# A change to a kernel

A Trainium2 kernel in Tile. Each change is traced through the code before it is run; then its result is given, and at the end why.

## The kernel

This version passes the check below.

~~~python
from contextlib import ExitStack
import concourse.bass as bass
import concourse.tile as tile
from concourse import mybir
from concourse.masks import make_identity
from concourse._compat import with_exitstack
F32 = mybir.dt.float32
BF16 = mybir.dt.bfloat16
AF = mybir.ActivationFunctionType
ALU = mybir.AluOpType
PSUM = bass.MemoryType.PSUM
DRAM = bass.MemoryType.DRAM
P = 128
L = 512
NEG = -3.0e38
OFF = -1.0e30
EXP_LN = "natural_log_exp_and_others"
class InOrder:
    def __init__(self, tc, engine):
        self.tc, self.engine = tc, engine
    def __getattr__(self, name):
        f = getattr(self.engine, name)
        return lambda *args, **kw: self.tc.keep_in_program_order(f(*args, **kw))
def bc(ap, shape):
    return ap.to_broadcast(list(shape))
@with_exitstack
def conv_attn_hybrid(ctx: ExitStack, tc: tile.TileContext, x, w_in, conv_w, conv_b, w_xproj, w_dt, b_dt,
                     a_log, d_param, w_out, w_kv, q_proj, gate_w, gate_b, weight1, weight2, out):
    nc = tc.nc
    NB, C, HH, WW = x.shape
    T = HH * WW
    NBLK = T // L
    NCH = T // P
    DI = w_in.shape[1] // 2
    NH2 = DI // P
    R, N = w_dt.shape[0], a_log.shape[1]
    NX = R + 2 * N
    KC = conv_w.shape[1]
    HD = q_proj.shape[0]
    E = gate_w.shape[0]
    HID = weight1.shape[2]
    NHB = HID // P
    O = weight2.shape[2]
    GC = C // 32
    assert C == P and O == P and NH2 == 2 and T % L == 0 and 2 * E == P and NB % 2 == 0
    x_f = x.rearrange("b c h w -> b c (h w)")
    out_f = out.rearrange("b c h w -> b c (h w)")
    dram = ctx.enter_context(tc.tile_pool(name="dram", bufs=1, space=DRAM))
    t2_d = dram.tile([NB, C, T], F32, name="t2_d")
    g_d = dram.tile([NB // 2, P, T], F32, name="g_d")
    const = ctx.enter_context(tc.tile_pool(name="const", bufs=1))
    ident = const.tile([P, P], F32, name="ident")
    make_identity(nc, ident)
    ones = const.tile([P, P], F32, name="ones")
    nc.gpsimd.memset(ones, 1.0)
    mean_w = const.tile([P, P], F32, name="mean_w")
    nc.gpsimd.memset(mean_w, 1.0 / C)
    eps = const.tile([P, 1], F32, name="eps")
    nc.gpsimd.memset(eps, 1e-5)
    def chunk_mean(ps, src, blk):
        m = ps.tile([P, L], F32, tag="ps", name="mean_ps")
        nc.tensor.matmul(m, mean_w, src[:, bass.ts(blk, L)], start=True, stop=True)
        return m
    def token_rstd(act, ps, acc, pool, src):
        var = acc.tile([P, L], F32, tag="acc", name="var_ps")
        for blk in range(NBLK):
            m = chunk_mean(ps, src, blk)
            cen = pool.tile([P, L], F32, tag="cen", name="cen_s")
            nc.vector.tensor_tensor(cen, src[:, bass.ts(blk, L)], m, ALU.subtract)
            act(cen, cen, AF.Square)
            for c in range(L // P):
                k = blk * (L // P) + c
                nc.tensor.matmul(var[:, k : k + 1], cen[:, bass.ts(c, P)], mean_w[:, 0:1], start=True, stop=True)
        rstd = pool.tile([P, NCH], F32, tag="rstd", name="rstd")
        act(rstd, var[:, :NCH], AF.Sqrt, bias=eps)
        nc.vector.reciprocal(rstd, rstd)
        return rstd
    def layer_norm(ps, pool, dst, src, rstd, blk):
        m = chunk_mean(ps, src, blk)
        nc.vector.tensor_tensor(dst, src[:, bass.ts(blk, L)], m, ALU.subtract)
        diag = pool.tile([P, L // P, P], F32, tag="diag", name="diag")
        for c in range(L // P):
            k = blk * (L // P) + c
            nc.gpsimd.tensor_scalar(diag[:, c, :], ident, rstd[:, k : k + 1], None, ALU.mult)
        r = ps.tile([P, L], F32, tag="ps", name="rstd_ps")
        nc.tensor.matmul(r, ones, diag.rearrange("p c t -> p (c t)"), start=True, stop=True)
        nc.vector.tensor_tensor(dst, dst, r, ALU.mult)
    with ExitStack() as st:
        wp = st.enter_context(tc.tile_pool(name="wp", bufs=1))
        ps = st.enter_context(tc.tile_pool(name="ps", bufs=3, space=PSUM))
        acc = st.enter_context(tc.tile_pool(name="acc", bufs=1, space=PSUM))
        yps = st.enter_context(tc.tile_pool(name="yps", bufs=1, space=PSUM))
        bps = st.enter_context(tc.tile_pool(name="bps", bufs=1, space=PSUM))
        PE, DVE, ACT, POOL = (InOrder(tc, e) for e in (nc.tensor, nc.vector, nc.scalar, nc.gpsimd))
        cmat = wp.tile([P, P], F32, name="cmat")
        nc.vector.tensor_tensor(cmat, ident, mean_w, ALU.subtract)
        identb = wp.tile([P, P], BF16, name="identb")
        nc.vector.tensor_copy(identb, ident)
        maskb = wp.tile([P, P], BF16, name="maskb")
        gmat = wp.tile([P, P], F32, name="gmat")
        nc.gpsimd.memset(gmat, 1.0 / GC)
        gm3 = gmat.rearrange("p (g j) -> p g j", j=GC)
        nc.gpsimd.affine_select(out=gm3, in_=gm3, compare_op=ALU.is_ge, fill=0.0, base=0,
                                pattern=[[-GC, P // GC], [0, GC]], channel_multiplier=1)
        nc.gpsimd.affine_select(out=gm3, in_=gm3, compare_op=ALU.is_ge, fill=0.0, base=GC - 1,
                                pattern=[[GC, P // GC], [0, GC]], channel_multiplier=-1)
        wc = wp.tile([P, KC, DI], F32, name="wc")
        wz = wp.tile([P, DI], F32, name="wz")
        wx = wp.tile([P, NH2, NX], F32, name="wx")
        wdt = wp.tile([R, DI], F32, name="wdt")
        wo = wp.tile([P, NH2, C], F32, name="wo")
        a_neg = wp.tile([P, NH2, N], F32, name="a_neg")
        cb = wp.tile([P, NH2], F32, name="cb")
        bdt = wp.tile([P, NH2], F32, name="bdt")
        dpar = wp.tile([P, NH2], F32, name="dpar")
        wk = wp.tile([P, HD, P], F32, name="wk")
        wv = wp.tile([P, HD, P], F32, name="wv")
        q1 = wp.tile([P, 4, 2, 32], F32, name="q1")
        e1 = wp.tile([P, L // P * 4, 2, 32], F32, name="e1")
        lh = wp.tile([P, L], F32, name="lh")
        rh = wp.tile([P, L // P, 4, P], F32, name="rh")
        carry = wp.tile([P, L // P, P], F32, name="carry")
        negc = wp.tile([P, 1], F32, name="negc")
        nc.vector.memset(negc, NEG)
        nc.vector.memset(q1, 0.0)
        nc.vector.memset(e1, 0.0)
        nc.vector.memset(carry, 0.0)
        nc.vector.memset(lh, -1.0)
        for x in range(4):
            nc.vector.tensor_copy(rh[:, :, x, :], bc(ident[:, x : x + 1].unsqueeze(2), [P, L // P, P]))
        for x in range(4):
            nc.vector.tensor_copy(rh[64:, :, x, :], bc(ident[64:, 64 + x : 65 + x].unsqueeze(2), [64, L // P, P]))
        nc.sync.dma_start(wz, w_in[:, DI:])
        nc.sync.dma_start(wx, w_xproj.rearrange("(a p) j -> p a j", p=P))
        nc.sync.dma_start(wdt, w_dt)
        nc.sync.dma_start(wo, w_out.rearrange("(a p) j -> p a j", p=P))
        nc.sync.dma_start(a_neg, a_log.rearrange("(a p) n -> p a n", p=P))
        with nc.allow_non_contiguous_dma(reason="three small vectors"):
            nc.sync.dma_start(cb, conv_b.rearrange("(a p) -> p a", p=P))
            nc.sync.dma_start(bdt, b_dt.rearrange("(a p) -> p a", p=P))
            nc.sync.dma_start(dpar, d_param.rearrange("(a p) -> p a", p=P))
        nc.scalar.activation(a_neg, a_neg, AF.Exp)
        nc.vector.tensor_scalar(a_neg, a_neg, -1.0, None, ALU.mult)
        with tc.tile_pool(name="prep", bufs=1) as prep:
            mask = prep.tile([P, P], F32, name="mask")
            nc.gpsimd.memset(mask, 0.0)
            nc.gpsimd.affine_select(out=mask, in_=mask, compare_op=ALU.is_ge, fill=OFF, base=0,
                                    pattern=[[1, P]], channel_multiplier=-1)
            nc.vector.tensor_copy(maskb, mask)
            wxs = prep.tile([P, DI], F32, name="wxs")
            nc.sync.dma_start(wxs, w_in[:, :DI])
            cw = prep.tile([P, DI, KC], F32, name="cw")
            nc.sync.dma_start(cw, conv_w.partition_broadcast(P))
            for k in range(KC):
                nc.vector.tensor_tensor(wc[:, k, :], wxs, cw[:, :, k], ALU.mult)
            qn = prep.tile([HD, P], F32, name="qn")
            nc.sync.dma_start(qn, q_proj)
            qt_ps = ps.tile([P, L], F32, tag="ps", name="qt_ps")
            nc.tensor.transpose(qt_ps[:, :HD], qn, ident[:HD, :HD])
            for g in range(2):
                nc.vector.tensor_copy(q1[:, :, g, g], qt_ps[:, 4 * g : 4 * g + 4])
            kvn = prep.tile([P, HD, 2, C], F32, name="kvn")
            nc.sync.dma_start(kvn, w_kv.rearrange("(h d two) c -> d h two c", h=HD, two=2))
            for j, dst in ((0, wk), (1, wv)):
                for g in range(HD // 4):
                    tp = ps.tile([P, 4, P], F32, tag="ps", name="kvt_ps")
                    for h in range(4):
                        nc.tensor.transpose(tp[:, h, :], kvn[:, 4 * g + h, j, :], ident)
                    nc.vector.tensor_copy(dst[:, bass.ts(g, 4), :], tp)
        xp = st.enter_context(tc.tile_pool(name="xp", bufs=2))
        xbp = st.enter_context(tc.tile_pool(name="xbp", bufs=2))
        xsp = st.enter_context(tc.tile_pool(name="xsp", bufs=1))
        mp = st.enter_context(tc.tile_pool(name="mp", bufs=2))
        m1 = st.enter_context(tc.tile_pool(name="m1", bufs=1))
        dap = st.enter_context(tc.tile_pool(name="dap", bufs=8))
        hp_ = st.enter_context(tc.tile_pool(name="hp", bufs=2))
        bcp = st.enter_context(tc.tile_pool(name="bcp", bufs=4))
        tmp = st.enter_context(tc.tile_pool(name="tmp", bufs=5))
        vp_ = st.enter_context(tc.tile_pool(name="vp", bufs=L // P))
        a1 = st.enter_context(tc.tile_pool(name="a1", bufs=1))
        stp = st.enter_context(tc.tile_pool(name="stp", bufs=2))
        bcd = st.enter_context(tc.tile_pool(name="bcd", bufs=3, space=DRAM))
        NK = NB * NBLK
        blocks, gn, res, att = {}, {}, {}, {}
        def load_exp():
            tc.keep_in_program_order(nc.scalar.preload_act_table_set(EXP_LN))
        def softplus(out_, in_, bias):
            ACT.activation(out_, in_, AF.Exp, bias=bias); ACT.activation(out_, out_, AF.Ln, bias=1.0)
        def bank(name):
            return ps.tile([P, L], F32, tag="ps", name=name)
        def short(name):
            return tmp.tile([P, L], F32, tag="tmp", name=name)
        def gn_load(b, i):
            if i == 0:
                gn[b] = dict(stats=stp.tile([P, NBLK, 6], F32, tag="stats", name="stats"))
            t = xsp.tile([P, L], F32, tag="xs", name="xs")
            nc.sync.dma_start(t, x_f[b, :, bass.ts(i, L)])
            gn[b]["t"] = t
        def gn_stats(b, i):
            DVE.bn_stats(gn[b]["stats"][:, i, :], gn[b]["t"])
        def gn_end(b):
            mv = stp.tile([P, 2], F32, tag="mv", name="mv")
            DVE.bn_aggr(mv, gn[b]["stats"].rearrange("p a b -> p (a b)"))
            gp = bank("gn_ps")
            PE.matmul(gp[:, 0:1], gmat, mv[:, 0:1], start=True, stop=True)
            gs = stp.tile([P, 4], F32, tag="gs", name="gs")
            DVE.tensor_copy(gs[:, 0:1], gp[:, 0:1])
            DVE.tensor_tensor(gs[:, 1:2], mv[:, 0:1], gs[:, 0:1], ALU.subtract)
            DVE.tensor_tensor(gs[:, 1:2], gs[:, 1:2], gs[:, 1:2], ALU.mult)
            DVE.tensor_tensor(gs[:, 1:2], gs[:, 1:2], mv[:, 1:2], ALU.add)
            gp2 = bank("gn_ps2")
            PE.matmul(gp2[:, 0:1], gmat, gs[:, 1:2], start=True, stop=True)
            ACT.activation(gs[:, 2:3], gp2[:, 0:1], AF.Ln, bias=eps)
            ACT.activation(gs[:, 3:4], gs[:, 2:3], AF.Exp, scale=-0.5)
            DVE.tensor_scalar(gs[:, 1:2], gs[:, 0:1], gs[:, 3:4], -1.0, ALU.mult, ALU.mult)
            gn[b]["gs"] = gs
        def load_block(k):
            b, i = divmod(k, NBLK)
            t = xbp.tile([P, KC - 1 + L], F32, tag="xb", name="xb")
            if i == 0:
                POOL.memset(t[:, : KC - 1], 0.0)
                nc.sync.dma_start(t[:, KC - 1 :], x_f[b, :, :L])
            else:
                nc.sync.dma_start(t, x_f[b, :, i * L - (KC - 1) : (i + 1) * L])
            blocks[k] = dict(k=k, b=b, i=i, xb=t)
        def norm_block(k):
            w = blocks[k]
            t, gs = w["xb"], gn[w["b"]]["gs"]
            t = t[:, KC - 1 :] if w["i"] == 0 else t
            ACT.activation(t, t, AF.Identity, bias=gs[:, 1:2], scale=gs[:, 3:4])
        def conv(k, a):
            w = blocks[k]
            pt = w[f"xs{a}"] = bank("xs_ps")
            for t in range(KC):
                PE.matmul(pt, wc[:, t, bass.ts(a, P)], w["xb"][:, t : t + L], start=(t == 0), stop=(t == KC - 1))
        def conv_silu(k):
            w = blocks[k]
            xc = w["xc"] = mp.tile([P, NH2, L], F32, tag="xc", name="xc")
            for a in range(NH2):
                ACT.activation(xc[:, a, :], w[f"xs{a}"], AF.Silu, bias=cb[:, a : a + 1])
        def gate_silu(k):
            w = blocks[k]
            z = w["z"] = m1.tile([P, NH2, L], F32, tag="z", name="z")
            for a in range(NH2):
                pt = bank("z_ps")
                PE.matmul(pt, wz[:, bass.ts(a, P)], w["xb"][:, KC - 1 :], start=True, stop=True)
                ACT.activation(z[:, a, :], pt, AF.Silu)
        def xproj(k):
            w = blocks[k]
            pt = bank("dbl_ps")
            for a in range(NH2):
                PE.matmul(pt[:NX, :], wx[:, a, :], w["xc"][:, a, :], start=(a == 0), stop=(a == NH2 - 1))
            dbl = w["dbl"] = m1.tile([NX, L], F32, tag="dbl", name="dbl")
            ACT.copy(dbl, pt[:NX, :])
            bcs = w["bcs"] = bcd.tile([2 * N, L], F32, tag="bcs", name="bcs")
            nc.sync.dma_start(bcs, dbl[R:, :])
        def delta(k):
            w = blocks[k]
            d = w["delta"] = mp.tile([P, NH2, L], F32, tag="delta", name="delta")
            for a in range(NH2):
                pt = bank("dt_ps")
                PE.matmul(pt, wdt[:, bass.ts(a, P)], w["dbl"][:R, :], start=True, stop=True)
                softplus(d[:, a, :], pt, bdt[:, a : a + 1])
        def delta_x(k):
            w = blocks[k]
            du = w["du"] = m1.tile([P, NH2, L], F32, tag="du", name="du")
            DVE.tensor_tensor(du, w["delta"], w["xc"], ALU.mult)
        def skip(k):
            xc = blocks[k]["xc"]
            for a in range(NH2):
                ACT.activation(xc[:, a, :], xc[:, a, :], AF.Copy, scale=dpar[:, a : a + 1])
        def load_bc(k, n):
            w = blocks[k]
            t = w["bc", n] = bcp.tile([P, 2, L], F32, tag="bc", name="bct")
            nc.sync.dma_start(t, w["bcs"][n : n + N + 1 : N, :].partition_broadcast(P))
        def decay(k, n):
            w = blocks[k]
            da = w["da", n] = dap.tile([P, NH2, L], F32, tag="da", name="da")
            for a in range(NH2):
                ACT.activation(da[:, a, :], w["delta"][:, a, :], AF.Exp, scale=a_neg[:, a, n : n + 1])
        def scan(k, n):
            w = blocks[k]
            b, i = w["b"], w["i"]
            if n == 0 and i == 0:
                gn[b]["state"] = stp.tile([P, N, NH2], F32, tag="state", name="state")
            bt, da = w.pop(("bc", n)), w["da", n]
            bx = bps.tile([P, NH2, L], F32, tag="bx", name="bx")
            DVE.tensor_tensor(bx, w["du"], bc(bt[:, 0:1, :], [P, NH2, L]), ALU.mult)
            h = w["h", n] = hp_.tile([P, NH2, L], F32, tag="h", name="h")
            for a in range(NH2):
                DVE.tensor_tensor_scan(h[:, a, :], da[:, a, :], bx[:, a, :],
                                       0.0 if i == 0 else gn[b]["state"][:, n, a : a + 1], ALU.mult, ALU.add)
            POOL.tensor_tensor(da, h, bc(bt[:, 1:2, :], [P, NH2, L]), ALU.mult)
        def keep_state(k, n):
            w = blocks[k]
            h = w.pop(("h", n))
            if w["i"] < NBLK - 1:
                ACT.copy(gn[w["b"]]["state"][:, n, :], h[:, :, L - 1])
        def add_y(k, n):
            w = blocks[k]
            if n < 0:
                w["y"] = yps.tile([P, L // P, DI], F32, tag="y", name="y_ps")
                src = w["xc"]
            else:
                src = w.pop(("da", n))
            for c in range(L // P):
                for a in range(NH2):
                    PE.matmul(w["y"][:, c, bass.ts(a, P)], src[:, a, bass.ts(c, P)], ident,
                              start=(n < 0 and c % 2 == 0 and a == 0), stop=(n == N - 1),
                              is_transpose=True, skip_group_check=True)
        def take_y(k):
            w = blocks[k]
            yt = w["yt"] = m1.tile([P, L // P, DI], F32, tag="yt", name="yt")
            for c in range(0, L // P, 2):
                ACT.copy(yt[:, c : c + 2, :], w["y"][:, c : c + 2, :])
        def turn_y(k):
            w = blocks[k]
            for a in range(NH2):
                yb = w[f"yb{a}"] = bank("yb_ps")
                for c in range(L // P):
                    PE.transpose(yb[:, bass.ts(c, P)], w["yt"][:, c, bass.ts(a, P)], ident)
        def gate(k):
            w = blocks[k]
            for a in range(NH2):
                DVE.tensor_tensor(w["z"][:, a, :], w[f"yb{a}"], w["z"][:, a, :], ALU.mult)
        def out_proj(k):
            w = blocks[k]
            w["o"] = bank("o_ps")
            for a in range(NH2):
                PE.matmul(w["o"], wo[:, a, :], w["z"][:, a, :], start=(a == 0), stop=(a == NH2 - 1))
        def load_residual(b):
            res[b] = xp.tile([P, T], F32, tag="xt", name="xt")
            nc.sync.dma_start(res[b], x_f[b])
        def residual(k):
            w = blocks.pop(k)
            J = L // HH
            xv = res[w["b"]].rearrange("p (i j) -> p j i", j=WW)[:, w["i"] * J : (w["i"] + 1) * J, :]
            DVE.tensor_tensor(xv, xv, w["o"].rearrange("p (j i) -> p j i", j=J), ALU.add)
        def where(m):
            b, i = divmod(m, NBLK)
            return b, i, res[b][:, bass.ts(i, L)]
        def ln_center(m):
            b, i, xs = where(m)
            s = att[m] = dict(cen=bank("cen_ps"))
            PE.matmul(s["cen"], cmat, xs, start=True, stop=True)
            s["sq"] = short("sq")
            ACT.activation(s["sq"], s["cen"], AF.Square)
        def ln_scale(m):
            s = att[m]
            var = bank("var_ps")
            PE.matmul(var, mean_w, s.pop("sq"), start=True, stop=True)
            s["rstd"] = short("rstd")
            ACT.activation(s["rstd"], var, AF.Ln, bias=eps)
            ACT.activation(s["rstd"], s["rstd"], AF.Exp, scale=-0.5)
        def ln_apply(m):
            s = att[m]
            s["xn"] = a1.tile([P, L], F32, tag="xn", name="xn", bufs=2)
            DVE.tensor_tensor(s["xn"], s.pop("cen"), s.pop("rstd"), ALU.mult)
        def key(m, h):
            s = att[m]
            kp = bank("k_ps")
            PE.matmul(kp, wk[:, h, :], s["xn"], start=True, stop=True)
            s["kt", h] = short("kt")
            ACT.activation(s["kt", h], kp, AF.Silu)
        def score(m, g):
            s = att[m]
            if g == 0:
                s["s"] = acc.tile([P, L], F32, tag="acc", name="s_ps")
            for j in range(4):
                PE.matmul(s["s"][32 * j : 32 * j + 32, :], q1[:, j, g, :], s.pop(("kt", 4 * g + j)),
                          start=(g == 0), stop=(g == 1))
        def score_max(m):
            b, i = divmod(m, NBLK)
            s = att[m]
            if i == 0:
                gn[b]["mx"] = stp.tile([P, 1], F32, tag="mx0", name="mx0")
                gn[b]["den"] = stp.tile([P, 1], F32, tag="den0", name="den0")
            s["le"] = a1.tile([P, L], F32, tag="le", name="le")
            mx = s["mx"] = a1.tile([P, L], F32, tag="mx", name="mx")
            DVE.tensor_tensor_scan(mx, bc(negc, [P, L]), s["s"], NEG if i == 0 else gn[b]["mx"], ALU.max, ALU.max)
            DVE.tensor_copy(gn[b]["mx"], mx[:, L - 1 : L])
            DVE.tensor_tensor(s["le"], s["s"], mx, ALU.subtract)
            for u in range(2):
                for q in range(2):
                    r = 64 * u + 32 * q
                    nc.sync.dma_start(lh[64 * u + 2 * q : 64 * u + 2 * q + 2, :], s["le"][r : r + 2, :])
        def score_exp(m):
            s = att[m]
            s["e"] = a1.tile([P, L], F32, tag="e", name="e")
            ACT.activation(s["e"], s.pop("le"), AF.Exp)
        def score_sum(m):
            b, i = divmod(m, NBLK)
            s = att[m]
            DVE.tensor_tensor_scan(s["mx"], bc(ones[:, 0:1], [P, L]), s["e"], 0.0 if i == 0 else gn[b]["den"],
                                   ALU.mult, ALU.add)
            DVE.tensor_copy(gn[b]["den"], s["mx"][:, L - 1 : L])
            et = bank("et_ps")
            for c in range(L // P):
                PE.transpose(et[:, bass.ts(c, P)], s["e"][:, bass.ts(c, P)], ident)
            etv = et.rearrange("p (n q) -> p n q", q=32)[:, :, 0:2]
            ACT.copy(e1.rearrange("p n g q -> p n (g q)")[:, :, 0::33], etv)
        def score_log(m):
            s = att[m]
            ACT.activation(s["mx"], s["mx"], AF.Ln)
            for u in range(2):
                for q in range(2):
                    r = 64 * u + 32 * q
                    for g in range(2):
                        nc.sync.dma_start(rh[64 * u + 4 : 64 * u + 5, :, 2 * q + g, :], s["mx"][r + g : r + g + 1, :])
            ACT.activation(s["e"], s.pop("mx"), AF.Exp, scale=-1.0)
        def value(m, c, g):
            s = att[m]
            if g == 0:
                s["v", c] = vp_.tile([P, HD, P], F32, tag="v", name="v")
            hs = bass.ts(g, 4)
            vp = ps.tile([P, 4, P], F32, tag="ps", name="v_ps")
            PE.matmul(vp.rearrange("p h d -> p (h d)"), s["xn"][:, bass.ts(c, P)],
                      wv[:, hs, :].rearrange("p h d -> p (h d)"), start=True, stop=True)
            ACT.activation(s["v", c][:, hs, :], vp, AF.Silu)
        def weights(m, c):
            s = att[m]
            wm = s["wm", c] = a1.tile([P, 2, 2, 2, P], F32, tag="wm", name="wm", bufs=2)
            for u in range(2):
                rows = slice(64 * u, 64 * u + 5)
                rp = bank("w_ps")
                PE.matmul(rp, identb, bc(maskb.unsqueeze(1), [P, 4, P]), start=True, stop=False)
                PE.matmul(rp, lh[rows, bass.ts(c, P)], rh[rows, c].rearrange("p x t -> p (x t)"),
                          start=False, stop=True)
                ACT.activation(wm[:, u].rearrange("p q g t -> p (q g t)"), rp, AF.Exp)
        def attend(m, c):
            s = att[m]
            if c == 0:
                s["o"] = acc.tile([P, L], F32, tag="acc", name="ao_ps")
            cols, v, wm = bass.ts(c, P), s.pop(("v", c)), s.pop(("wm", c))
            for h in range(HD):
                g, j = divmod(h, 4)
                PE.matmul(s["o"][:, cols], v[:, h, :], wm[:, j // 2, j % 2, g, :], start=(c == 0 and h == 0),
                          stop=(h == HD - 1), skip_group_check=True)
            cp = s["cp", c] = bank("carry_ps")
            for g in range(2):
                for j in range(4):
                    PE.matmul(cp[32 * j : 32 * j + 32, :P], e1[:, 4 * c + j, g, :], v[:, 4 * g + j, :],
                              start=(g == 0), stop=(g == 1))
        def carry_on(m, c):
            s = att[m]
            cp = s.pop(("cp", c))
            if m % NBLK == 0 and c == 0:
                DVE.tensor_copy(carry[:, 0, :], cp[:, :P])
            else:
                DVE.tensor_tensor(carry[:, c, :], carry[:, (c - 1) % 4, :], cp[:, :P], ALU.add)
        def attend_before(m, c):
            s = att[m]
            if m % NBLK or c:
                PE.matmul(s["o"][:, bass.ts(c, P)], carry[:, (c - 1) % 4, :], s["e"][:, bass.ts(c, P)], start=False,
                          stop=True, skip_group_check=True)
        def finish(m):
            b, i, xs = where(m)
            s = att.pop(m)
            DVE.scalar_tensor_tensor(xs, s["o"], 1.0 / HD, xs, ALU.mult, ALU.add)
            nc.sync.dma_start(t2_d[b, :, bass.ts(i, L)], xs)
        LAG = NBLK + 1
        LEAD = 5
        order = [(k, n) for k in range(NK) for n in range(N)]
        made = 0
        def decays(k, n, count):
            nonlocal made
            for _ in range(count):
                if made < len(order) and made <= k * N + n + LEAD and order[made][0] in blocks \
                        and "delta" in blocks[order[made][0]]:
                    decay(*order[made])
                    made += 1
        for i in range(NBLK):
            gn_load(0, i)
            gn_stats(0, i)
        gn_load(1, 0)
        gn_stats(1, 0)
        load_exp()
        gn_end(0)
        load_block(0)
        norm_block(0)
        conv(0, 0)
        conv(0, 1)
        conv_silu(0)
        xproj(0)
        delta(0)
        delta_x(0)
        load_exp()
        for n in range(4):
            load_bc(0, n)
        decays(0, 0, 5)
        for k in range(NK + LAG + 1):
            b, i = divmod(k, NBLK)
            cur = k if k < NK else None
            prev = k - 1 if 0 <= k - 1 < NK else None
            nxt = k + 1 if k + 1 < NK else None
            m = k - LAG if LAG <= k < NK + LAG else None
            mp_ = k - LAG - 1 if k > LAG else None
            mn = k - LAG + 1 if 0 <= k - LAG + 1 < NK else None
            stat = divmod(k + 1 + NBLK, NBLK)
            stat = stat if stat[0] < NB else None
            def slot(n):
                if n == 0:
                    if mp_ is not None:
                        attend(mp_, 3)
                        attend_before(mp_, 2)
                    if prev is not None:
                        add_y(prev, N - 2)
                    if m is not None:
                        key(m, 0), key(m, 1), key(m, 2)
                    if mp_ is not None:
                        carry_on(mp_, 2)
                if n == 1:
                    if mp_ is not None:
                        attend_before(mp_, 3)
                    if prev is not None:
                        add_y(prev, N - 1)
                    if m is not None:
                        key(m, 3), key(m, 4)
                    if mp_ is not None:
                        carry_on(mp_, 3)
                        finish(mp_)
                    if m is not None:
                        score(m, 0)
                    if nxt is not None:
                        norm_block(nxt)
                    if cur is not None:
                        skip(cur)
                    if prev is not None:
                        take_y(prev)
                if n == 2:
                    if m is not None:
                        key(m, 5), key(m, 6), key(m, 7)
                    if prev is not None:
                        turn_y(prev)
                    if cur is not None:
                        add_y(cur, -1)
                if n == 3:
                    load_exp()
                    if m is not None:
                        score(m, 1)
                        score_max(m)
                    if prev is not None:
                        gate(prev)
                if n == 4:
                    if prev is not None:
                        out_proj(prev)
                    if m is not None:
                        score_exp(m)
                    if nxt is not None:
                        conv(nxt, 0)
                if n == 5:
                    if prev is not None:
                        residual(prev)
                    if m is not None:
                        score_sum(m)
                    if nxt is not None:
                        conv(nxt, 1)
                if n == 6 and m is not None:
                    score_log(m)
                if n == 7:
                    if nxt is not None:
                        conv_silu(nxt)
                    if cur is not None:
                        gate_silu(cur)
                    if nxt is not None:
                        xproj(nxt)
                if 7 <= n <= 9 and m is not None:
                    for x in ((0, 1), (2, 3, 4), (5, 6, 7))[n - 7]:
                        value(m, x // 2, x % 2)
                if n == 9 and nxt is not None:
                    delta(nxt)
                if n == 10:
                    load_exp()
                    if mn is not None:
                        ln_center(mn)
                if n == 11 and mn is not None:
                    ln_scale(mn)
                if m is not None:
                    if 11 <= n <= 14:
                        weights(m, n - 11)
                    if n >= 12:
                        c = n - 12
                        if c < 3:
                            attend(m, c)
                        if c == 1:
                            attend_before(m, 0)
                            carry_on(m, 0)
                        if c == 3:
                            attend_before(m, 1)
                            carry_on(m, 1)
                if n == 13 and mn is not None:
                    ln_apply(mn)
            for n in range(N):
                if cur is not None:
                    scan(cur, n)
                    later = k * N + n + 4
                    if later < NK * N and order[later][0] in blocks and "bcs" in blocks[order[later][0]]:
                        load_bc(*order[later])
                    if n:
                        keep_state(cur, n - 1)
                    if n == N - 1 and nxt is not None:
                        delta_x(nxt)
                if prev is not None and n == 0:
                    keep_state(prev, N - 1)
                slot(n)
                if cur is not None and n >= 2:
                    add_y(cur, n - 2)
                if 3 <= n <= 6 or n >= 10:
                    decays(k, n, 2)
                if n == 0 and nxt is not None:
                    load_block(nxt)
                if n == 0 and i == 1 and cur is not None:
                    load_residual(b)
                if n == 8 and stat is not None:
                    gn_load(*stat)
                if n == 12 and stat is not None:
                    gn_stats(*stat)
                if n == 14 and stat is not None and stat[1] == NBLK - 1:
                    gn_end(stat[0])
    ff = ctx.enter_context(tc.tile_pool(name="ff", bufs=1))
    pooled = ff.tile([P, E, NB], F32, name="pooled")
    with ExitStack() as st:
        ps = st.enter_context(tc.tile_pool(name="rps", bufs=4, space=PSUM))
        acc = st.enter_context(tc.tile_pool(name="racc", bufs=1, space=PSUM))
        lps = st.enter_context(tc.tile_pool(name="lps", bufs=1, space=PSUM))
        big = st.enter_context(tc.tile_pool(name="big", bufs=1))
        tp_ = st.enter_context(tc.tile_pool(name="tp", bufs=2))
        rp_ = st.enter_context(tc.tile_pool(name="rp", bufs=2))
        gn = rp_.tile([E, C], F32, name="gn", bufs=1)
        nc.sync.dma_start(gn, gate_w)
        gt_ps = ps.tile([P, L], F32, tag="ps", name="gt_ps")
        nc.tensor.transpose(gt_ps[:, :E], gn, ident[:E, :E])
        gt = rp_.tile([P, E], F32, name="gt", bufs=1)
        nc.vector.tensor_copy(gt, gt_ps[:, :E])
        gb = rp_.tile([P, 1], F32, name="gb", bufs=1)
        for j in range(2):
            nc.sync.dma_start(gb[j * E : (j + 1) * E, :], gate_b.unsqueeze(1))
        for pr in range(NB // 2):
            xn2, rstd = [], []
            for j in range(2):
                t = tp_.tile([P, T], F32, tag=f"t{j}", name=f"t_{pr}_{j}")
                for i in range(4):
                    sl = bass.ts(i, T // 4)
                    nc.sync.dma_start(t[:, sl], t2_d[2 * pr + j, :, sl])
                xn2.append(t)
                rstd.append(token_rstd(nc.scalar.activation, ps, acc, rp_, t))
            lg = big.tile([P, T], F32, tag="lg", name="lg")
            for i in range(NBLK):
                lp = lps.tile([P, L], F32, tag="lp", name="lp")
                for j in range(2):
                    dst = xn2[j][:, bass.ts(i, L)]
                    layer_norm(ps, rp_, dst, xn2[j], rstd[j], i)
                    nc.tensor.matmul(lp[j * E : (j + 1) * E, :], gt, dst, start=True, stop=True)
                nc.scalar.activation(lg[:, bass.ts(i, L)], lp, AF.Identity, bias=gb)
            top = rp_.tile([P, 8], F32, tag="top", name="top")
            nc.vector.max(top, lg)
            neg = rp_.tile([P, 1], F32, tag="neg", name="neg")
            nc.vector.tensor_scalar(neg, top[:, 0:1], -1.0, None, ALU.mult)
            g = big.tile([P, T], F32, tag="g", name="g")
            den = rp_.tile([P, 1], F32, tag="sden", name="sden")
            nc.scalar.activation(g, lg, AF.Exp, bias=neg, accum_out=den)
            nc.vector.reciprocal(den, den)
            rep = big.tile([P, T], F32, tag="rep", name="rep")
            nc.vector.match_replace(out=rep, in_to_replace=top, in_values=lg, imm_value=NEG)
            nc.vector.tensor_tensor(rep, rep, lg, ALU.not_equal)
            nc.vector.scalar_tensor_tensor(g, g, den, rep, ALU.mult, ALU.mult)
            nc.sync.dma_start(g_d[pr], g)
            pl = [acc.tile([P, L], F32, tag=f"pl{j}", name=f"pl{j}") for j in range(2)]
            for k in range(NCH):
                tps = ps.tile([P, 4, P], F32, tag="ps", name="tps")
                for j in range(2):
                    nc.tensor.transpose(tps[:, j, :], xn2[j][:, bass.ts(k, P)], ident)
                nc.tensor.transpose(tps[:, 2, :], g[:, bass.ts(k, P)], ident)
                tt = rp_.tile([P, 3, P], F32, tag="tt", name="tt")
                nc.any.tensor_copy(tt, tps[:, :3, :])
                for j in range(2):
                    nc.tensor.matmul(pl[j][:, :E], tt[:, j, :], tt[:, 2, j * E : (j + 1) * E],
                                     start=(k == 0), stop=(k == NCH - 1))
            for j in range(2):
                nc.vector.tensor_copy(pooled[:, :, 2 * pr + j], pl[j][:, :E])
    ot = ff.tile([P, NB, E], F32, name="ot")
    with ExitStack() as st:
        ps = st.enter_context(tc.tile_pool(name="eps", bufs=2, space=PSUM))
        wpool = st.enter_context(tc.tile_pool(name="ew", bufs=2))
        ep = st.enter_context(tc.tile_pool(name="ep", bufs=1))
        hp = st.enter_context(tc.tile_pool(name="hp", bufs=2))
        EG = 4
        b1n = ep.tile([E, HID], F32, name="b1n")
        nc.sync.dma_start(b1n, weight1[:, C, :])
        b2n = ep.tile([E, O], F32, name="b2n")
        nc.sync.dma_start(b2n, weight2[:, HID, :])
        b1t = ep.tile([P, E, NHB], F32, name="b1t")
        b2t = ep.tile([P, E], F32, name="b2t")
        for k in range(NHB):
            tp = ps.tile([P, L], F32, tag="ps", name="b1_ps")
            nc.tensor.transpose(tp[:, :E], b1n[:, bass.ts(k, P)], ident[:E, :E])
            nc.vector.tensor_copy(b1t[:, :, k], tp[:, :E])
        tp = ps.tile([P, L], F32, tag="ps", name="b2_ps")
        nc.tensor.transpose(tp[:, :E], b2n, ident[:E, :E])
        nc.vector.tensor_copy(b2t, tp[:, :E])
        for e0 in range(0, E, EG):
            w1 = wpool.tile([P, EG, HID], F32, tag="w1", name="w1")
            nc.sync.dma_start(w1, weight1[e0 : e0 + EG, :C, :].rearrange("e c h -> c e h"))
            w2 = wpool.tile([P, EG, NHB, O], F32, tag="w2", name="w2")
            for e in range(EG):
                nc.sync.dma_start(w2[:, e], weight2[e0 + e, :HID, :].rearrange("(k p) o -> p k o", p=P))
            hps = ps.tile([P, EG * NHB, NB], F32, tag="hps", name="hps")
            for e in range(EG):
                for k in range(NHB):
                    nc.tensor.matmul(hps[:, e * NHB + k, :], w1[:, e, bass.ts(k, P)], pooled[:, e0 + e, :],
                                     start=True, stop=True)
            hs = hp.tile([P, EG * NHB, NB], F32, tag="hs", name="hs")
            bias = b1t[:, e0 : e0 + EG, :].rearrange("p e k -> p (e k)").unsqueeze(2)
            nc.vector.tensor_tensor(hs, hps, bc(bias, [P, EG * NHB, NB]), ALU.add)
            nc.scalar.activation(hs, hs, AF.Gelu)
            ops = ps.tile([P, EG, NB], F32, tag="ops", name="ops")
            for e in range(EG):
                for k in range(NHB):
                    nc.tensor.matmul(ops[:, e, :], w2[:, e, k, :], hs[:, e * NHB + k, :],
                                     start=(k == 0), stop=(k == NHB - 1))
            nc.vector.tensor_tensor(ot.rearrange("p b e -> p e b")[:, e0 : e0 + EG, :], ops,
                                    bc(b2t[:, e0 : e0 + EG].unsqueeze(2), [P, EG, NB]), ALU.add)
    with ExitStack() as st:
        ps = st.enter_context(tc.tile_pool(name="cps", bufs=4, space=PSUM))
        cp = st.enter_context(tc.tile_pool(name="cp", bufs=2))
        for pr in range(NB // 2):
            tp = ps.tile([P, L], F32, tag="ps", name="on_ps")
            nc.tensor.transpose(tp[:, :P], ot[:, 2 * pr : 2 * pr + 2, :].rearrange("p b e -> p (b e)"), ident)
            on = cp.tile([P, O], F32, tag="on", name="on")
            nc.vector.tensor_copy(on, tp[:, :P])
            g = cp.tile([P, T], F32, tag="g", name="gc")
            nc.sync.dma_start(g, g_d[pr])
            for j in range(2):
                b = 2 * pr + j
                t = cp.tile([P, T], F32, tag=f"t{j}", name=f"tc{j}")
                nc.sync.dma_start(t, t2_d[b])
                rows = slice(j * E, (j + 1) * E)
                for i in range(NBLK):
                    sl = bass.ts(i, L)
                    fp = ps.tile([P, L], F32, tag="ps", name="f_ps")
                    nc.tensor.matmul(fp, on[rows, :], g[rows, sl], start=True, stop=True)
                    nc.vector.tensor_tensor(t[:, sl], t[:, sl], fp, ALU.add)
                nc.sync.dma_start(out_f[b], t)
_INS = ["x", "L0_conv_W_in", "L0_conv_conv_w", "L0_conv_conv_b", "L0_conv_W_xproj", "L0_conv_W_dt", "L0_conv_b_dt",
        "L0_conv_A_log", "L0_conv_D_param", "L0_conv_W_out", "L1_attn_W_kv", "L1_attn_q_proj", "L1_ffn_gate_w",
        "L1_ffn_gate_b", "L1_ffn_weight1", "L1_ffn_weight2"]
def kernel(**inputs):
    import numpy as _np
    import concourse.bacc as _bacc
    import concourse.tile as _tile
    from concourse import mybir as _mybir
    from concourse.bass_utils import run_bass_kernel_spmd as _run
    nc = _bacc.Bacc("TRN2", target_bir_lowering=False, num_devices=1)
    arrays, args = {}, []
    for name in _INS:
        a = _np.ascontiguousarray(inputs[name])
        arrays[f"in_{name}_dram"] = a
        args.append(nc.dram_tensor(f"in_{name}_dram", a.shape, _mybir.dt.from_np(a.dtype), kind="ExternalInput").ap())
    args.append(nc.dram_tensor("out_0_dram", inputs["x"].shape, _mybir.dt.float32, kind="ExternalOutput").ap())
    with _tile.TileContext(nc) as tc:
        conv_attn_hybrid(tc, *args)
    r = _run(nc, [arrays], core_ids=[0])
    return r.results[0]["out_0_dram"]
~~~

## The check

Each version is built for the chip and then run in the instruction-level simulator with its race detector on. The run must end, and the outputs must be finite and agree with the reference within bounds. A version can fail by a data race, a semaphore race, a deadlock, NaN or inf, wrong values, a read of memory that it has not written, or a refusal by the build. The simulator fills memory that was never written with NaN and refuses most reads of bytes that still belong to an earlier tile. Tile gives a tile its slot at its first write; tiles of one tag take their slots in the order in which the code first writes them, while other ready work may be reordered; a deadlock over slots is found when the kernel is built.

## Change 1, to the kernel above

~~~diff
--- before.py
+++ after.py
@@ -172,7 +172,7 @@
         xsp = st.enter_context(tc.tile_pool(name="xsp", bufs=1))
         mp = st.enter_context(tc.tile_pool(name="mp", bufs=2))
         m1 = st.enter_context(tc.tile_pool(name="m1", bufs=1))
-        dap = st.enter_context(tc.tile_pool(name="dap", bufs=8))
+        dap = st.enter_context(tc.tile_pool(name="dap", bufs=9))
         hp_ = st.enter_context(tc.tile_pool(name="hp", bufs=2))
         bcp = st.enter_context(tc.tile_pool(name="bcp", bufs=4))
         tmp = st.enter_context(tc.tile_pool(name="tmp", bufs=5))
@@ -278,14 +278,16 @@
             da = w["da", n] = dap.tile([P, NH2, L], F32, tag="da", name="da")
             for a in range(NH2):
                 ACT.activation(da[:, a, :], w["delta"][:, a, :], AF.Exp, scale=a_neg[:, a, n : n + 1])
+        def product(k, n):
+            w = blocks[k]
+            bx = w["bx"] = bps.tile([P, NH2, L], F32, tag="bx", name="bx")
+            DVE.tensor_tensor(bx, w["du"], bc(w["bc", n][:, 0:1, :], [P, NH2, L]), ALU.mult)
         def scan(k, n):
             w = blocks[k]
             b, i = w["b"], w["i"]
             if n == 0 and i == 0:
                 gn[b]["state"] = stp.tile([P, N, NH2], F32, tag="state", name="state")
-            bt, da = w.pop(("bc", n)), w["da", n]
-            bx = bps.tile([P, NH2, L], F32, tag="bx", name="bx")
-            DVE.tensor_tensor(bx, w["du"], bc(bt[:, 0:1, :], [P, NH2, L]), ALU.mult)
+            bt, da, bx = w.pop(("bc", n)), w["da", n], w.pop("bx")
             h = w["h", n] = hp_.tile([P, NH2, L], F32, tag="h", name="h")
             for a in range(NH2):
                 DVE.tensor_tensor_scan(h[:, a, :], da[:, a, :], bx[:, a, :],
@@ -343,6 +345,8 @@
             b, i, xs = where(m)
             s = att[m] = dict(cen=bank("cen_ps"))
             PE.matmul(s["cen"], cmat, xs, start=True, stop=True)
+        def ln_square(m):
+            s = att[m]
             s["sq"] = short("sq")
             ACT.activation(s["sq"], s["cen"], AF.Square)
         def ln_scale(m):
@@ -354,7 +358,7 @@
             ACT.activation(s["rstd"], s["rstd"], AF.Exp, scale=-0.5)
         def ln_apply(m):
             s = att[m]
-            s["xn"] = a1.tile([P, L], F32, tag="xn", name="xn", bufs=2)
+            s["xn"] = a1.tile([P, L], F32, tag="xn", name="xn")
             DVE.tensor_tensor(s["xn"], s.pop("cen"), s.pop("rstd"), ALU.mult)
         def key(m, h):
             s = att[m]
@@ -380,6 +384,8 @@
             DVE.tensor_tensor_scan(mx, bc(negc, [P, L]), s["s"], NEG if i == 0 else gn[b]["mx"], ALU.max, ALU.max)
             DVE.tensor_copy(gn[b]["mx"], mx[:, L - 1 : L])
             DVE.tensor_tensor(s["le"], s["s"], mx, ALU.subtract)
+        def spread_weights(m):
+            s = att[m]
             for u in range(2):
                 for q in range(2):
                     r = 64 * u + 32 * q
@@ -394,6 +400,8 @@
             DVE.tensor_tensor_scan(s["mx"], bc(ones[:, 0:1], [P, L]), s["e"], 0.0 if i == 0 else gn[b]["den"],
                                    ALU.mult, ALU.add)
             DVE.tensor_copy(gn[b]["den"], s["mx"][:, L - 1 : L])
+        def turn_weights(m):
+            s = att[m]
             et = bank("et_ps")
             for c in range(L // P):
                 PE.transpose(et[:, bass.ts(c, P)], s["e"][:, bass.ts(c, P)], ident)
@@ -429,12 +437,12 @@
                 ACT.activation(wm[:, u].rearrange("p q g t -> p (q g t)"), rp, AF.Exp)
         def attend(m, c):
             s = att[m]
-            if c == 0:
+            if c % 2 == 0:
                 s["o"] = acc.tile([P, L], F32, tag="acc", name="ao_ps")
-            cols, v, wm = bass.ts(c, P), s.pop(("v", c)), s.pop(("wm", c))
+            cols, v, wm = bass.ts(c % 2, P), s.pop(("v", c)), s.pop(("wm", c))
             for h in range(HD):
                 g, j = divmod(h, 4)
-                PE.matmul(s["o"][:, cols], v[:, h, :], wm[:, j // 2, j % 2, g, :], start=(c == 0 and h == 0),
+                PE.matmul(s["o"][:, cols], v[:, h, :], wm[:, j // 2, j % 2, g, :], start=(c % 2 == 0 and h == 0),
                           stop=(h == HD - 1), skip_group_check=True)
             cp = s["cp", c] = bank("carry_ps")
             for g in range(2):
@@ -451,15 +459,16 @@
         def attend_before(m, c):
             s = att[m]
             if m % NBLK or c:
-                PE.matmul(s["o"][:, bass.ts(c, P)], carry[:, (c - 1) % 4, :], s["e"][:, bass.ts(c, P)], start=False,
+                PE.matmul(s["o"][:, bass.ts(c % 2, P)], carry[:, (c - 1) % 4, :], s["e"][:, bass.ts(c, P)], start=False,
                           stop=True, skip_group_check=True)
-        def finish(m):
+        def finish(m, half):
             b, i, xs = where(m)
-            s = att.pop(m)
-            DVE.scalar_tensor_tensor(xs, s["o"], 1.0 / HD, xs, ALU.mult, ALU.add)
-            nc.sync.dma_start(t2_d[b, :, bass.ts(i, L)], xs)
+            s = att[m] if half == 0 else att.pop(m)
+            xs = xs[:, bass.ts(half, L // 2)]
+            DVE.scalar_tensor_tensor(xs, s["o"][:, : L // 2], 1.0 / HD, xs, ALU.mult, ALU.add)
+            nc.sync.dma_start(t2_d[b, :, i * L + half * (L // 2) : i * L + (half + 1) * (L // 2)], xs)
         LAG = NBLK + 1
-        LEAD = 5
+        LEAD = 6
         order = [(k, n) for k in range(NK) for n in range(N)]
         made = 0
         def decays(k, n, count):
@@ -487,7 +496,7 @@
         load_exp()
         for n in range(4):
             load_bc(0, n)
-        decays(0, 0, 5)
+        decays(0, 0, 6)
         for k in range(NK + LAG + 1):
             b, i = divmod(k, NBLK)
             cur = k if k < NK else None
@@ -498,28 +507,22 @@
             mn = k - LAG + 1 if 0 <= k - LAG + 1 < NK else None
             stat = divmod(k + 1 + NBLK, NBLK)
             stat = stat if stat[0] < NB else None
-            def slot(n):
+            def before(n):
+                if n == 7 and m is not None:
+                    score_sum(m)
+            def beside(n):
                 if n == 0:
-                    if mp_ is not None:
-                        attend(mp_, 3)
-                        attend_before(mp_, 2)
                     if prev is not None:
                         add_y(prev, N - 2)
                     if m is not None:
                         key(m, 0), key(m, 1), key(m, 2)
                     if mp_ is not None:
-                        carry_on(mp_, 2)
+                        finish(mp_, 0)
                 if n == 1:
-                    if mp_ is not None:
-                        attend_before(mp_, 3)
                     if prev is not None:
                         add_y(prev, N - 1)
                     if m is not None:
                         key(m, 3), key(m, 4)
-                    if mp_ is not None:
-                        carry_on(mp_, 3)
-                        finish(mp_)
-                    if m is not None:
                         score(m, 0)
                     if nxt is not None:
                         norm_block(nxt)
@@ -541,56 +544,85 @@
                         score_max(m)
                     if prev is not None:
                         gate(prev)
+                    if mp_ is not None:
+                        weights(mp_, 2)
                 if n == 4:
+                    if mp_ is not None:
+                        weights(mp_, 3)
+                        attend(mp_, 2)
+                if n == 5:
+                    if m is not None:
+                        spread_weights(m)
                     if prev is not None:
                         out_proj(prev)
-                    if m is not None:
-                        score_exp(m)
+                    if mp_ is not None:
+                        attend(mp_, 3)
+                        attend_before(mp_, 2)
+                        carry_on(mp_, 2)
+                if n == 6:
                     if nxt is not None:
                         conv(nxt, 0)
-                if n == 5:
+                    if mp_ is not None:
+                        attend_before(mp_, 3)
                     if prev is not None:
                         residual(prev)
-                    if m is not None:
-                        score_sum(m)
+                    if mp_ is not None:
+                        carry_on(mp_, 3)
+                    if m is not None:
+                        score_exp(m)
+                if n == 7:
+                    if mp_ is not None:
+                        finish(mp_, 1)
                     if nxt is not None:
                         conv(nxt, 1)
-                if n == 6 and m is not None:
-                    score_log(m)
-                if n == 7:
-                    if nxt is not None:
                         conv_silu(nxt)
+                if n == 8:
                     if cur is not None:
                         gate_silu(cur)
+                    if m is not None:
+                        turn_weights(m)
                     if nxt is not None:
                         xproj(nxt)
-                if 7 <= n <= 9 and m is not None:
-                    for x in ((0, 1), (2, 3, 4), (5, 6, 7))[n - 7]:
+                if 8 <= n <= 10 and m is not None:
+                    for x in ((0, 1), (2, 3, 4), (5, 6, 7))[n - 8]:
                         value(m, x // 2, x % 2)
-                if n == 9 and nxt is not None:
-                    delta(nxt)
-                if n == 10:
-                    load_exp()
+                if n == 11:
+                    if nxt is not None:
+                        delta(nxt)
                     if mn is not None:
                         ln_center(mn)
-                if n == 11 and mn is not None:
-                    ln_scale(mn)
-                if m is not None:
-                    if 11 <= n <= 14:
-                        weights(m, n - 11)
-                    if n >= 12:
-                        c = n - 12
-                        if c < 3:
-                            attend(m, c)
-                        if c == 1:
-                            attend_before(m, 0)
-                            carry_on(m, 0)
-                        if c == 3:
-                            attend_before(m, 1)
-                            carry_on(m, 1)
-                if n == 13 and mn is not None:
-                    ln_apply(mn)
+                    load_exp()
+                    if m is not None:
+                        score_log(m)
+                if n == 12:
+                    if mn is not None:
+                        ln_square(mn)
+                        ln_scale(mn)
+                    if m is not None:
+                        weights(m, 0)
+                if n == 13:
+                    if m is not None:
+                        weights(m, 1)
+                        attend(m, 0)
+                        attend_before(m, 0)
+                if n == 14:
+                    if mn is not None:
+                        ln_apply(mn)
+                    if m is not None:
+                        attend(m, 1)
+                        carry_on(m, 0)
+                if n == 15 and m is not None:
+                    attend_before(m, 1)
+                    carry_on(m, 1)
             for n in range(N):
+                before(n)
+                if cur is not None:
+                    if n == 0 and k:
+                        delta_x(k)
+                    product(cur, n)
+                if n == 12 and stat is not None:
+                    gn_stats(*stat)
+                beside(n)
                 if cur is not None:
                     scan(cur, n)
                     later = k * N + n + 4
@@ -598,14 +630,11 @@
                         load_bc(*order[later])
                     if n:
                         keep_state(cur, n - 1)
-                    if n == N - 1 and nxt is not None:
-                        delta_x(nxt)
                 if prev is not None and n == 0:
                     keep_state(prev, N - 1)
-                slot(n)
                 if cur is not None and n >= 2:
                     add_y(cur, n - 2)
-                if 3 <= n <= 6 or n >= 10:
+                if 3 <= n <= 7 or n >= 12:
                     decays(k, n, 2)
                 if n == 0 and nxt is not None:
                     load_block(nxt)
@@ -613,8 +642,6 @@
                     load_residual(b)
                 if n == 8 and stat is not None:
                     gn_load(*stat)
-                if n == 12 and stat is not None:
-                    gn_stats(*stat)
                 if n == 14 and stat is not None and stat[1] == NBLK - 1:
                     gn_end(stat[0])
     ff = ctx.enter_context(tc.tile_pool(name="ff", bufs=1))
~~~

### Trace

1. The diff, in order.
   - `dap` goes from 8 to 9 slots of `[P, 2, 512]` F32.
   - `product` takes the `bx` write (tag `bx`, one slot, two PSUM banks) out of `scan`.
   - `ln_square` leaves `ln_center`, and `xn` goes from 2 slots to 1.
   - `spread_weights` (DMAs into `lh`) leaves `score_max`, and `turn_weights` (`et` bank, `e1`) leaves `score_sum`.
   - `attend`, `attend_before` and `finish` work on halves, with two `acc` tiles per block and columns `c % 2`.
   - `LEAD` becomes 6 and the first `decays` makes 6.
   - `slot` becomes `before`/`beside`, now ahead of `scan`. Most stages move. `residual` goes from n=5 to n=6, and the last `finish` from n=1 to n=7.
   - `delta_x` moves to n=0 of its own block, `gn_stats` goes before `beside`, and `decays` runs at n 3..7 and 12..15.

2. `da`: is each one made before its scan, within 9 slots? The prologue makes 0..5. Step n=3 brings `made` to 8, n=4 to 10, n=5 to 12, n=6 to 13 (limit 12) and n=7 to 14. At n=7 `add_y` has consumed 5, so 6..13 are live: 8 tiles. Steps 12 to 15 bring `made` to 16, 18, 20 and 22. `delta(nxt)` ran at n=11, so entries of the next block are allowed. The next block starts with six made, the state of the start again, and at most 8 are live.

3. `bx` and `bc`: `product(cur, n)` reads `w["bc", n]`, put there by `load_bc` four steps earlier. Entry (k+1, 0) is loaded at n=12, after `xproj(nxt)` at n=8 sets `bcs`. `w.pop("bx")` follows in the same step, so one slot suffices. `delta_x(k)` at n=0 precedes both `product(k, 0)` and the in-place `skip(k)` at n=1. `du` of k-1 has had its last read at n=15.

4. Space: T is not printed. With T=4096, KC=4, HD=8, R=8, N=16, the bytes per partition are: const 1568, wp 34880, xp 32768, xbp 4160, xsp 2048, mp 16384, m1 14336, dap 36864, hp 8192, bcp 16384, tmp 10240, vp 16384, a1 16384, stp 896. The sum is 211488, against about 208 KiB. It fits under those assumed sizes, and a second `xn` slot of 2048 would not have. PSUM stays at 3+1+2+2 = 8 banks.

5. `xn` with one slot: `ln_apply(mn)` at n=14 writes it. The last reader of the old tile is `value` at n=10, so the single slot is free by then.

6. Banks of tag `ps`, three slots, at each new write.
   - n=2: `yb0` and `yb1` live until `gate` at n=3.
   - n=4: `cp2`. n=5: `o`, then `cp3`, which makes three; `carry_on(2)` then frees one.
   - n=6: `xs0` is the third beside `o` and `cp3`, and both of those end in n=6. n=7: `xs1` is the second.
   - n=11..14: `cen` plus one transient or `cp0`; `ln_apply` ends `cen` before `cp1`. `gn_end` runs beside `cp1` alone.
   - No write meets three live tiles.

7. `acc`, one slot: the first half is written from n=13 and read by `finish(mp_, 0)` at n=0. `s_ps` is written at n=1 and 3 and read in `score_max` at n=3. The second half is written at n=4..6 and read at n=7. These do not overlap. The first matmul of each half has `start=True`, which clears the bank's bits; the Trainium skill's PSUM page says later matmuls then overwrite where the bit is clear, so column block 1 starts fresh. `carry` order is 0 at n=14, 1 at n=15, 2 at n=5, 3 at n=6, each read before the next is needed.

8. Shared score tiles: `weights(mp_, 3)` at n=4 reads `lh` before `spread_weights(m)` at n=5. `attend(mp_, 3)` at n=5 reads `e1` before `turn_weights(m)` at n=8. `attend_before(mp_, 3)` at n=6 reads `e` before `score_exp(m)` in the same step. `score_log(m)` at n=11 overwrites `e` only after `turn_weights`. `rh` likewise changes at n=11. `wm` has two live at most, and `v` of c=2,3 ends at n=5, before n=8. All of these keep program order.

9. `res`, tag `xt`, two slots of T: does moving `finish` past `residual` matter? `load_residual(b)` runs at `i == 1`, n=0, so at k = b·NBLK+1. For b=2 it needs the slot of `res[0]`, as `res[1]` is still in use.
   - The last user of `res[0]` is `finish(mp_, 1)` for block NBLK-1. With LAG = NBLK+1, `mp_ = k - LAG - 1`, so that block is met at k = 2·NBLK+1: the same k.
   - It now stands at n=7. Its line is `DVE.scalar_tensor_tensor(xs, s["o"][:, : L // 2], ...)`, followed by a DMA out of `xs`.
   - At the same k, `prev` is block 2·NBLK, the first block of b=2, and `residual(prev)` at n=6 does `DVE.tensor_tensor(xv, xv, w["o"]..., ALU.add)` on `res[2]`.

10. Can the Vector engine run them the other way? Both go through `DVE = InOrder`, which calls `keep_in_program_order`. So `residual` (n=6) waits for the load of `res[2]`; that load waits for the release of `res[0]`; the release waits for `finish(mp_, 1)` (n=7), which is behind `residual` on the same ordered engine. That closes a circle. Before the change `finish` stood at n=1 and `residual` at n=5, so the load had its slot in time.

11. The circle needs NB of at least 3, hence 4 with `NB % 2 == 0`. NB is not printed. The loops over `NB // 2` pairs, the `t_{pr}_{j}` names and the load placed at `i == 1`, next to the old `finish`, suggest more than two images. With NB=2 each image has its own slot and nothing waits.

12. Weighing: tiles, banks and values otherwise hold, and the tight SBUF sum fits under the assumed sizes. The one fault is the slot cycle on `xt`. It is certain on every schedule when NB is 4 or more, and it would be found while the kernel is being built. The forecast is a deadlock; the remaining chance rests on NB being 2.

Verdict before the run: it deadlocks (chance of passing: 14 in 100).

### Result

The version deadlocked.

~~~text
DeadlockException: Deadlock detected!
Tile xt_8834 (needed by I-8835, InstDMACopy from kernel.py::335) is waiting for a slot of tag 'xt' (without tag= or offset=, a tile's tag is its name) of pool 'xp' (bufs=2); all of that tag's slots are held by xt_3905, xt_711.
Tile xb_9458 (needed by I-9459, InstDMACopy from kernel.py::224) is waiting for a slot of tag 'xb' (without tag= or offset=, a tile's tag is its name) of pool 'xbp' (bufs=2); all of that tag's slots are held by xb_8209, xb_8832.
Tile xs_9793 (needed by I-9794, InstDMACopy from kernel.py::197) is waiting for a slot of tag 'xs' (without tag= or offset=, a tile's tag is its name) of pool 'xsp' (bufs=1); all of that tag's slots are held by xs_9171.
Tile bct_9081 (needed by I-9082, InstDMACopy from kernel.py::275) is waiting for a slot of tag 'bc' of pool 'bcp' (bufs=4); all of that tag's slots are held by bct_8909, bct_8949, bct_8999, bct_9048.
Tile z_ps_9133 (needed by I-9134, InstMatmult from kernel.py::23) is waiting for a slot of tag 'ps' of pool 'ps' (bufs=3); all of that tag's slots are held by carry_ps_9033, o_ps_9022, z_ps_9130.
If the tiles on a line above must be live at the same time, raise bufs= for their tag or give some of them another tag.
  line 787, in kernel: with _tile.TileContext(nc) as tc:
~~~

## Trying a fix

Steps 9 and 10 hold. Tag `xt` has `bufs=2`: the load of `xt_8834` waits while `xt_3905` and `xt_711` hold both slots. `residual(prev)` must follow `finish(mp_, 1)`; moving it into n=7 keeps the split and both attention stages where the change put them.

~~~diff
--- before.py
+++ after.py
@@ -565,6 +565,4 @@
                     if mp_ is not None:
                         attend_before(mp_, 3)
-                    if prev is not None:
-                        residual(prev)
                     if mp_ is not None:
                         carry_on(mp_, 3)
@@ -574,4 +572,6 @@
                     if mp_ is not None:
                         finish(mp_, 1)
+                    if prev is not None:
+                        residual(prev)
                     if nxt is not None:
                         conv(nxt, 1)
~~~

`finish(mp_, 1)` no longer stands behind the residual that needs its slot, so the load can start. Bank `o` lives one step longer, but `cp3` ends in n=6 and `residual` stands before `conv(nxt, 1)`, so tag `ps` stays within three. The last residual of an image still precedes `ln_center` at n=11. The remaining risk is the SBUF total, 211488 of about 212,800 bytes under assumed sizes, or a fault the deadlock hid. Chance of passing: 87 in 100.

The patched version passed the check.

The pass confirms that the slot cycle on `xt` is gone and that the SBUF pools fit; it was not run on a chip. The patch cures the fault for the check. "must follow" binds only at `i == 1`, where the third and later images are loaded. On every block the residual now also stands behind `score_sum(m)` and `product(cur, 7)`, and bank `o` is held longer. Another place to mend, which was not run, is within n=6 of change 1: `carry_on(mp_, 3)` and then `finish(mp_, 1)`, both put between `attend_before(mp_, 3)` and `residual(prev)`. They have to stand in that order, because `finish(mp_, 1)` pops the entry of `att` that `carry_on(mp_, 3)` reads.

## Why change 1 failed

The rule comes from the code's ordering wrapper and the two slots of `xp`: on an engine kept in program order, the last user of the outgoing tile has to stand ahead of the first user of its successor. Before the change `finish(mp_)` at n=1 stood ahead of `residual(prev)` at n=5, which protected the same load.

On a chip. The build stops while the instructions are being ordered, so no program exists and nothing reaches a chip.

The trace in hindsight. The forecast was right. Steps 9 and 10 decided it, and the patched version, which changes only the order they named, passed.

Step 2 holds when "`add_y` has consumed 5" is read as entry 5: `add_y(cur, n - 2)` runs from n=2 and before `decays`, so at n=7 entries 0..5 are gone, and the live range 6..13 and the total of 8 are right.

Step 4 rested on assumed sizes, and step 11 guessed at NB. The message settles step 11: a third `xt` tile was wanted while two were held, so with `NB % 2 == 0` NB is at least 4. The pass shows that the pools fit; the byte total itself remains tied to its assumed sizes.

To carry over. When a stage that last uses a rotating tile is moved later on an engine held in program order, find the step that loads the tile's successor, and check that no user of the successor stands ahead of that stage on the same engine.
